# A change to a kernel

A Trainium2 kernel in Tile for eight cores. Each change is traced through the code before it is run; then its result is given, and at the end why.

## The inputs

From the reference program:

~~~python
kernel_name = 'mk_sandwich_d1_jaxref_r8_7ac624'
~~~

The reference program's inputs, by name, type and shape, before any split over the cores:

~~~text
L0_attn_hidden_states: bfloat16 [4, 256, 512]
L0_attn_Wq: bfloat16 [4096, 512]
L0_attn_Wk_down: bfloat16 [256, 512]
L0_attn_Wv_down: bfloat16 [256, 512]
L0_attn_Wk_up: bfloat16 [1024, 256]
L0_attn_Wv_up: bfloat16 [1024, 256]
L0_attn_Wo: bfloat16 [512, 4096]
L0_ffn_gate_w: bfloat16 [16, 512]
L0_ffn_w_gate_up: bfloat16 [16, 256, 512]
L0_ffn_w_down: bfloat16 [16, 512, 128]
L0_ffn_shared_w_gate_up: bfloat16 [1024, 512]
L0_ffn_shared_w_down: bfloat16 [512, 512]
~~~

## The kernel

This version passes the check below.

~~~python
from contextlib import ExitStack
from concourse import mybir
import concourse.bass as bass
from concourse.masks import make_identity
from concourse.libnrt import PhysicalAddress, get_dma_mask_from_physical, logical_to_physical_core_id
BF = mybir.dt.bfloat16
F32 = mybir.dt.float32
ALU = mybir.AluOpType
ACTF = mybir.ActivationFunctionType
AX = mybir.AxisListType
PLAN = """
Qm00 Km0 Qe00/v Qm01 Ke0/v S010 Qe01/a Vm0 R010/v S000 E010/a Qm11 Ve0/v R000/v E000/a S011 Qm10 R011/v Qe11/v
Vm1 E011/a Qe10/v Km1 S111 C00/v Ve1/v Ke1/a S100 Qm20 R111/v E111/a N000/v Qm21 R100/v Qe20/a T000 E100/a
Qm31 Qe21/v X000/v C01/v S200 N011/p O00 Qe31/a R200/v Qm30 E200/a N010/p Y00/v S311 S211 C10/v R311/v W00
N100/p Qe30/a C20/v R211/v E311/a S300 N200/p T100 R300/v S310 X100/a T011 T010 E300/a X011/v O10 T200 X010/v
S210 R310/v O01 X200/v Y10/a S110 C30/v Y01/v O20 E310/a N300/p W10 R110/v E110/a Y20/v T300 W01 X300/v E211/a
C11/v C31/v R210/v N110/p O30 W20 E210/a Y30/v N111/p N311/v W30 N310/v C21/v N211/v T111 N210/v send0/a xch0
T310 X111/v T110 X310/a T210 X110/v T211 X210/v T311 X211/a O11 X311/v O21 z0/v Y11/a O31 L10/v Y21/a W11
Y31/a L20/v p10/p W21 m10/p L30/v x10/v p20/p W31 hn0/v hf0 send1/a xch1 he0/v za1 lg0 fix0/p U04 g10/v th0/a
z1 tab/a g20/v U01 L11/v Bm00 sl04/a U02 sl01/a A04/v Be00/a p11/p L21/v M01/p U00 sl02/a L31/v m11/p A01/v
p21/p x11/v Bm01 sl00/a U03 Be01/a M00/p hn1/v M02/p A00/v hf1 sl03/a fix1/p he1/v A02/v lg1 U14 g11/v th1/a
U10 g21/v sl14/a M03/p A14/v pick/p Bm10 A03/v sl10/a U12 Be10/v M10/v U11 A10/v sl12/a U13 sl11/a M11/v A11/v
Bm11 sl13/a Dp4 Be11/v Dp1 M13/v Dp0 M12/v A13/v Do0 A12/v Dp3 Dp2 Do2 send2/a xch2 Do1 Do4 Do3 z2
"""
EPS = 1e-5
SCALE = 1.0 / (128.0 ** 0.5)
ALL8 = [list(range(8))]
def input_shard_spec():
    return {
        "L0_attn_hidden_states": (("core_a", "core_b"), None, None),
        "L0_attn_Wq": ("hbm", None),
        "L0_attn_Wk_up": ("hbm", None),
        "L0_attn_Wv_up": ("hbm", None),
        "L0_attn_Wo": (None, "hbm"),
        "L0_ffn_w_gate_up": ("hbm", None, None),
        "L0_ffn_w_down": ("hbm", None, None),
        "L0_ffn_shared_w_down": (None, "hbm"),
    }
def phys_of(arm, rank):
    return logical_to_physical_core_id(arm.logical - arm.logical % 8 + rank, arm.node_id_4)
def n_engines(arm, src, dst):
    return bin(get_dma_mask_from_physical(phys_of(arm, src) % 128, phys_of(arm, dst))).count("1")
def route(arm, dst_rank):
    phys = phys_of(arm, dst_rank)
    pa = PhysicalAddress.from_phys(phys, node_id=arm.node_id_4)
    return dict(pid=pa.pnc, routing_id=pa.rid, dma_engine_mask=get_dma_mask_from_physical(int(arm) % 128, phys))
def kernel(tc, ins, outs):
    nc = tc.nc
    x = ins["L0_attn_hidden_states"]
    wq, wkd, wvd = ins["L0_attn_Wq"], ins["L0_attn_Wk_down"], ins["L0_attn_Wv_down"]
    wku, wvu, wo = ins["L0_attn_Wk_up"], ins["L0_attn_Wv_up"], ins["L0_attn_Wo"]
    gw, wgu, wdn = ins["L0_ffn_gate_w"], ins["L0_ffn_w_gate_up"], ins["L0_ffn_w_down"]
    sgu, sdn = ins["L0_ffn_shared_w_gate_up"], ins["L0_ffn_shared_w_down"]
    out = outs[0]
    with tc.sbuf_pool(name="const", bufs=1) as cp, tc.sbuf_pool(name="wts", bufs=1) as wp, \
            tc.sbuf_pool(name="act", bufs=1) as ap, tc.sbuf_pool(name="work", bufs=3) as kp, ExitStack() as stack:
        x_sb = [ap.tile([128, 512], BF, name=f"x_sb{c}") for c in range(2)]
        nc.sync.dma_start(out=x_sb[0][:], in_=x[0, 0:128, :])
        nc.sync.dma_start(out=x_sb[1][:], in_=x[0, 128:256, :])
        gw_nat = wp.tile([16, 512], BF, name="gw_nat")
        nc.gpsimd.dma_start(out=gw_nat[:], in_=gw[:, :])
        own = nc.sync.partition_id() % 2
        wkdT = wp.tile([128, 4, 256], BF, name="wkdT")
        wvdT = wp.tile([128, 4, 256], BF, name="wvdT")
        nc.sync.dma_start_transpose(out=wkdT[:], in_=wkd[:, :])
        nc.sync.dma_start_transpose(out=wvdT[:], in_=wvd[:, :])
        wkuT = wp.tile([128, 2, 512], BF, name="wkuT")
        wvuT = wp.tile([128, 2, 512], BF, name="wvuT")
        wq01 = [wp.tile([128, 4, 512], BF, name=f"wqT{g}") for g in range(2)]
        wq23 = wp.tile([128, 4, 1024], BF, name="wqT23")
        wo_2 = [wp.tile([128, 8, 512], BF, name=f"woT{g}") for g in range(2)]
        wqT = [wq01[0][:], wq01[1][:], wq23[:, :, 0:512], wq23[:, :, 512:1024]]
        woT = [wo_2[g // 2][:, (g % 2) * 4:(g % 2) * 4 + 4, :] for g in range(4)]
        nc.sync.dma_start_transpose(out=wq01[0][:], in_=wq[0:512, :])
        nc.sync.dma_start_transpose(out=wkuT[:], in_=wku[:, :])
        nc.sync.dma_start_transpose(out=wvuT[:], in_=wvu[:, :])
        nc.sync.dma_start_transpose(out=wq01[1][:], in_=wq[512:1024, :])
        nc.sync.dma_start_transpose(out=wq23[:], in_=wq[1024:2048, :])
        for g in range(2):
            nc.sync.dma_start_transpose(out=wo_2[g][:], in_=wo[:, g * 1024:(g + 1) * 1024])
        gwT = wp.tile([128, 4, 16], BF, name="gwT")
        sguT = wp.tile([128, 4, 512], BF, name="sguT")
        sdnT = wp.tile([128, 2, 512], BF, name="sdnT")
        wgu_f = wgu.rearrange("e i h -> (e i) h")
        wdn_f = wdn.rearrange("e h i -> (e h) i")
        wguT = [wp.tile([128, 4, n], BF, name=f"wguT{n}") for n in (1536, 512)]
        wdnT = [wp.tile([128, 1, 2048], BF, name=f"wdnT{n}") for n in range(2)]
        def load_gu(n):
            nc.sync.dma_start_transpose(out=wguT[n][:], in_=wgu_f[n * 1536:1536 + n * 512, :])
        def load_dn(n):
            nc.sync.dma_start_transpose(out=wdnT[n][:], in_=wdn_f[n * 2048:(n + 1) * 2048, :])
        def load_gs():
            for n in range(2):
                nc.sync.dma_start_transpose(out=sguT[:, :, n * 256:(n + 1) * 256], in_=sgu[bass.ds(own * 256 + n * 512, 256), :])
        def load_sdn():
            nc.sync.dma_start_transpose(out=sdnT[:], in_=sdn[:, :])
        load_gu(0)
        ident = cp.tile([128, 128], BF, name="ident")
        make_identity(nc, ident[:])
        mask = cp.tile([128, 256], F32, name="mask")
        nc.gpsimd.memset(mask[:], 0.0)
        nc.gpsimd.affine_select(out=mask[:, 128:256], in_=mask[:, 128:256], compare_op=ALU.is_ge, fill=-1e9,
                                base=0, pattern=[[-1, 128]], channel_multiplier=1)
        iota16 = cp.tile([128, 16], F32, name="iota16")
        nc.gpsimd.iota(out=iota16[:], pattern=[[1, 16]], base=0, channel_multiplier=0,
                       allow_small_or_imprecise_dtypes=True)
        pm = cp.tile([128, 2], F32, name="pm")
        nc.gpsimd.memset(pm[:, 0:1], 0.5)
        nc.gpsimd.memset(pm[:, 1:2], -0.5)
        mhalf = cp.tile([128, 1], F32, name="mhalf")
        nc.gpsimd.memset(mhalf[:], -0.5)
        gid = nc.gpsimd.partition_id() % 2
        nc.gpsimd.remote_dma_hostgen_rebase()
        gath = [ap.tile([128, 8, 256], BF, name=f"gath{c}") for c in range(2)]
        for c in range(2):
            nc.gpsimd.memset(gath[c][:], 0.0)
        epsb = cp.tile([128, 1], F32, name="epsb")
        nc.vector.memset(epsb[:], EPS)
        zeros = cp.tile([128, 512], BF, name="zeros")
        nc.vector.memset(zeros[:], 0.0)
        scr = cp.tile([128, 3], F32, name="scr")
        rank = cp.tile([128, 2], BF, name="rank")
        nc.scalar.activation(out=scr[:, 2:3], in_=epsb[:], func=ACTF.Sqrt)
        vid = nc.vector.partition_id() % 2
        nc.vector.tensor_copy(out=rank[:, 0:1], in_=zeros[:, bass.ds(vid, 1)])
        ET = mybir.EngineType
        order = {ET.PE, ET.DVE, ET.Activation, ET.Pool}
        pp = stack.enter_context(tc.psum_pool(name="ps", bufs=1))
        ms = ExitStack()
        ms.enter_context(tc.manual_schedule(engines=order))
        def bank(c, name):
            return pp.tile([128, 512], F32, name=name, tag=f"y{c}")
        y = [bank(c, f"y{c}") for c in range(2)]
        def wide(name, dt=F32):
            return pp.tile([128, 512], dt, name=name, tag="mm", bufs=4)
        def warm(n):
            wps = wide("wps")
            for _ in range(n):
                nc.tensor.matmul(wps[:], lhsT=zeros[:, 0:128], rhs=zeros[:], start=True, stop=True)
        warm(8)
        st = kp.tile([128, 2, 6], F32, name="x_st")
        mv = kp.tile([128, 2, 2], F32, name="x_mv")
        sd = [kp.tile([128, 1], F32, name="x_sd", bufs=2) for c in range(2)]
        rs = [kp.tile([128, 1], F32, name="x_rs", bufs=2) for c in range(2)]
        xn = [kp.tile([128, 512], BF, name="xn", bufs=2) for c in range(2)]
        xT = ap.tile([128, 4, 256], BF, name="xT")
        def x_stats(c):
            nc.vector.bn_aggr(out=mv[:, c, :], in_=st[:, c, :])
            nc.scalar.activation(out=sd[c][:], in_=mv[:, c, 1:2], func=ACTF.Sqrt, bias=epsb[:])
        def x_norm(c):
            if c:
                nc.vector.reciprocal(out=rs[c][:], in_=sd[c][:])
            nc.vector.tensor_scalar(out=xn[c][:], in0=x_sb[c][:], scalar1=mv[:, c, 0:1], scalar2=rs[c][:],
                                    op0=ALU.subtract, op1=ALU.mult)
        def x_flip(c):
            tp = pp.tile([128, 4, 128], BF, name="tp", tag="mm", bufs=4)
            for k in range(4):
                nc.tensor.transpose(tp[:, k, :], xn[c][:, k * 128:(k + 1) * 128], ident[:])
            eng = nc.vector.tensor_copy if c else nc.scalar.copy
            eng(out=xT[:, :, c * 128:(c + 1) * 128], in_=tp[:])
        nc.vector.bn_stats(out=st[:, 0, :], in_=x_sb[0][:])
        x_stats(0)
        nc.vector.bn_stats(out=st[:, 1, :], in_=x_sb[1][:])
        nc.vector.reciprocal(out=rs[0][:], in_=sd[0][:])
        x_stats(1)
        x_norm(0)
        gwp = pp.tile([128, 4, 16], BF, name="gwp", tag="s", bufs=2)
        for k in range(4):
            nc.tensor.transpose(gwp[:, k, :], gw_nat[:, k * 128:(k + 1) * 128], ident[0:16, 0:16])
        x_flip(0)
        x_norm(1)
        x_flip(1)
        warm(2)
        nc.vector.tensor_copy(out=gwT[:], in_=gwp[:])
        nc.scalar.activation(out=scr[:, 0:1], in_=epsb[:], func=ACTF.Exp)
        mxs = ap.tile([128, 2], F32, name="mxs")
        vxe = ap.tile([128, 2], F32, name="vxe")
        xc = [ap.tile([128, 512], F32, name=f"xc{c}") for c in range(2)]
        nc.gpsimd.tensor_copy(out=mxs[:], in_=mv[:, :, 0])
        nc.gpsimd.tensor_scalar(out=vxe[:], in0=mv[:, :, 1], scalar1=EPS, scalar2=None, op0=ALU.add)
        for c in range(2):
            nc.gpsimd.tensor_scalar(out=xc[c][:], in0=x_sb[c][:], scalar1=mxs[:, c:c + 1], scalar2=None, op0=ALU.subtract)
        iota8 = cp.tile([128, 8], F32, name="iota8")
        nc.gpsimd.tensor_copy(out=iota8[:], in_=iota16[:, bass.ds(gid * 8, 8)])
        cmpT = ap.tile([128, 4, 8, 32], BF, name="cmpT")
        xTv = xT[:].rearrange("p k (m jh jp) -> p k jp jh m", jh=4, jp=2)
        for half in range(2):
            lat = pp.tile([128, 4, 4, 32], F32, name="lat", tag="mm", bufs=4)
            for hq in range(4):
                hk = half * 4 + hq
                for k in range(4):
                    for q in range(4):
                        jp, w = q // 2, q % 2
                        wd = wvdT if w else wkdT
                        nc.tensor.matmul(lat[q * 32:(q + 1) * 32, :, hq, :],
                                         lhsT=wd[:, k, hk * 32:(hk + 1) * 32],
                                         rhs=xTv[:, k, jp], start=(k == 0), stop=(k == 3),
                                         tile_position=(0, q * 32))
            eng = nc.scalar.copy if half else nc.vector.tensor_copy
            eng(out=cmpT[:, :, half * 4:half * 4 + 4, :], in_=lat[:])
        kT = ap.tile([128, 4, 256], BF, name="kT")
        v_sb = ap.tile([128, 2, 512], BF, name="v_sb")
        got = [ap.tile([128, 512], BF, name=f"got{c}") for c in range(3)]
        y_sb = [ap.tile([128, 512], BF, name=f"y_sb{c}") for c in range(3)]
        x1 = ap.tile([128, 2, 512], F32, name="x1")
        x1o = ap.tile([128, 512], F32, name="x1o")
        zx = ap.tile([128, 512], F32, name="zx")
        hn = [ap.tile([128, 512], BF, name=f"hn{c}") for c in range(2)]
        hT = [ap.tile([128, 4, 128], BF, name=f"hT{c}") for c in range(2)]
        mixB = [ap.tile([128, 8, 128], BF, name=f"mixB{c}") for c in range(2)]
        aT = [ap.tile([128, 2, 2, 128], BF, name=f"aT{q}") for q in range(5)]
        t = {}
        n_down = [0]
        def small(name, n=1, dt=F32):
            return kp.tile([128, n], dt, name=name, bufs=2)
        def move(e, out, in_):
            (nc.scalar.copy if e == "a" else nc.vector.tensor_copy)(out=out, in_=in_)
        def ps(tag, shape, dt=F32):
            return pp.tile(shape, dt, name="ps_" + tag, tag=tag, bufs=4 if tag == "mm" else 2)
        def Km(e, hp):
            p = t["K", hp] = ps("mm", [128, 2, 256])
            for i in range(2):
                h = hp * 2 + i
                for c in range(2):
                    nc.tensor.matmul(p[:, i, :], lhsT=wkuT[:, c, h * 128:(h + 1) * 128],
                                     rhs=cmpT[:, c].rearrange("p a b -> p (a b)"), start=(c == 0), stop=(c == 1))
        def Ke(e, hp):
            move(e, kT[:, hp * 2:hp * 2 + 2, :], t["K", hp][:])
        def Vm(e, s):
            p = t["V", s] = ps("mm", [128, 512])
            for c in range(2):
                nc.tensor.matmul(p[:], lhsT=cmpT[:, 2 + c, s * 4:s * 4 + 4, :].rearrange("p a b -> p (a b)"),
                                 rhs=wvuT[:, c, :], start=(c == 0), stop=(c == 1))
        def Ve(e, s):
            move(e, v_sb[:, s, :], t["V", s][:])
        def Qm(e, g, hp):
            if ("q", g) not in t:
                t["q", g] = kp.tile([128, 2, 4, 128], BF, name="qT", bufs=4)
            p = t["Q", g, hp] = ps("mm", [128, 2, 256])
            for i in range(2):
                h = hp * 2 + i
                for k in range(4):
                    nc.tensor.matmul(p[:, i, :], lhsT=wqT[g][:, k, h * 128:(h + 1) * 128], rhs=xT[:, k, :],
                                     start=(k == 0), stop=(k == 3))
        def Qe(e, g, hp):
            move(e, t["q", g][:, :, hp * 2:hp * 2 + 2, :].rearrange("p c i t -> p i c t"),
                 t["Q", g, hp][:].rearrange("p i (c t) -> p i c t", c=2))
        def S(e, g, c, b):
            n, per = 128 * (c + 1), 4 // (c + 1)
            if ("P", g, c) not in t:
                t["P", g, c] = kp.tile([128, 4, n], BF, name="P", tag=f"P{c}", bufs=4)
                t["sum", g, c] = kp.tile([128, 4], F32, name="sums", tag="sums", bufs=8)
                t["max", g, c] = kp.tile([128, 4], F32, name="nmax", tag="nmax", bufs=8)
            p = t["S", g, c, b] = ps("s", [128, per, n])
            for i in range(per):
                nc.tensor.matmul(p[:, i, :], lhsT=t["q", g][:, c, b * per + i, :], rhs=kT[:, g, 0:n], start=True, stop=True)
        def R(e, g, c, b):
            n, per = 128 * (c + 1), 4 // (c + 1)
            sm = t["sm", g, c, b] = kp.tile([128, per, n], F32, name="sm", tag="sm", bufs=6)
            for i in range(per):
                h = b * per + i
                nc.vector.tensor_tensor_reduce(out=sm[:, i, :], in0=t["S", g, c, b][:, i, :], in1=mask[:, 256 - n:256],
                                               scale=-SCALE, scalar=3.0e38, op0=ALU.add, op1=ALU.min,
                                               accum_out=t["max", g, c][:, h:h + 1])
        def E(e, g, c, b):
            per = 4 // (c + 1)
            for i in range(per):
                h = b * per + i
                nc.scalar.activation(out=t["P", g, c][:, h, :], in_=t["sm", g, c, b][:, i, :], func=ACTF.Exp, scale=-1.0,
                                     bias=t["max", g, c][:, h:h + 1], accum_out=t["sum", g, c][:, h:h + 1])
        def C(e, g, c):
            rec = t["rec", g, c] = kp.tile([128, 4], F32, name="rec", tag="rec", bufs=8)
            nc.vector.reciprocal(out=rec[:], in_=t["sum", g, c][:])
        def N(e, g, c, b):
            n, per = 128 * (c + 1), 4 // (c + 1)
            p, rec = t["P", g, c], t["rec", g, c]
            if e == "p":
                hs = slice(b * per, (b + 1) * per)
                r_b = rec[:, hs].rearrange("p (h o) -> p h o", o=1).broadcast_to([128, per, n])
                nc.gpsimd.tensor_tensor(out=p[:, hs, :], in0=p[:, hs, :], in1=r_b, op=ALU.mult)
                return
            for h in range(b * per, (b + 1) * per):
                nc.vector.tensor_scalar(out=p[:, h, :], in0=p[:, h, :], scalar1=rec[:, h:h + 1], scalar2=None, op0=ALU.mult)
        def T(e, g, c, s):
            p = t["T", g, c, s] = ps("mm", [128, 4, 128], BF)
            for h in range(4):
                nc.tensor.transpose(p[:, h, :], t["P", g, c][:, h, s * 128:(s + 1) * 128], ident[:])
        def X(e, g, c, s):
            o = t["PT", g, c, s] = kp.tile([128, 512], BF, name="PT", tag="PT", bufs=6)
            move(e, o[:], t["T", g, c, s][:].rearrange("p h t -> p (h t)"))
        def O(e, g, c):
            p = t["O", g, c] = ps("mm", [128, 512])
            for s in range(c + 1):
                nc.tensor.matmul(p[:], lhsT=v_sb[:, s, g * 128:(g + 1) * 128], rhs=t["PT", g, c, s][:],
                                 start=(s == 0), stop=(s == c))
        def Y(e, g, c):
            o = t["oT", g, c] = kp.tile([128, 512], BF, name="oT", tag="oT", bufs=8)
            move(e, o[:], t["O", g, c][:])
        def W(e, g, c):
            o = t["oT", g, c]
            if g == 3:
                nc.vector.memset(got[c][:, 0:2], 0.0)
            for h in range(4):
                nc.tensor.matmul(y[c][:], lhsT=o[:, h * 128:(h + 1) * 128], rhs=woT[g][:, h, :],
                                 start=(g == 0 and h == 0), stop=(g == 3 and h == 3))
        def send(e, c):
            move(e, y_sb[c][:], t["yp"][:] if c == 2 else y[c][:])
        def xch(e, c):
            ms.close()
            with tc.collective(replica_groups=ALL8, shared_outs=[got[c][:]], sems=1, alternate_barrier_sems=True) as cc:
                (recv,) = cc.sems
                n_inc = set()
                for arm in tc.SwitchCoreId([ET.Pool], n=256):
                    kw = route(arm, arm.logical % 8 ^ 1)
                    n_inc.add(bin(kw["dma_engine_mask"]).count("1"))
                    cc.remote_dma(got[c][:], y_sb[c][:], remote_sem=recv, **kw)
                cc.wait_inc(recv, n_inc.pop(), acquire=[got[c][:]])
            if c == 0:
                load_gs()
            elif c == 1:
                load_gu(1)
                load_sdn()
                load_dn(0)
                load_dn(1)
            ms.enter_context(tc.manual_schedule(engines=order))
        def za(e, c):
            y[c] = bank(c, f"z{c}")
            nc.tensor.matmul(y[c][:], lhsT=ident[:], rhs=y_sb[c][:], start=True, stop=False)
        def z(e, c):
            if e == "v":
                y[c] = ap.tile([128, 512], F32, name=f"zs{c}")
                nc.vector.tensor_tensor(out=y[c][:], in0=y_sb[c][:], in1=got[c][:], op=ALU.add)
                return
            nc.tensor.matmul(t["yo"][:] if c == 2 else y[c][:], lhsT=ident[:], rhs=got[c][:], start=False, stop=True)
        def L1(e, c):
            stz, mvz, ve = small("stz", 6), small("mvz", 2), small("ve")
            t["mvz", c], t["ve", c] = mvz, ve
            nc.vector.bn_stats(out=stz[:], in_=y[c][:])
            nc.vector.bn_aggr(out=mvz[:], in_=stz[:])
            nc.vector.tensor_scalar(out=ve[:], in0=mvz[:, 1:2], scalar1=EPS, scalar2=None, op0=ALU.add)
        def p1(e, c):
            t["rsz", c] = small("rsz")
            nc.gpsimd.tensor_tensor(out=t["rsz", c][:], in0=t["ve", c][:], in1=mhalf[:], op=ALU.pow)
        def L2(e, c):
            t["cov", c] = small("cov")
            nc.vector.tensor_tensor_reduce(out=zx[:], in0=y[c][:], in1=xc[c][:], scale=2.0 / 512, scalar=0.0,
                                           op0=ALU.mult, op1=ALU.add, accum_out=t["cov", c][:])
        def L3(e, c):
            u, rsz = small("u"), t["rsz", c]
            t["v1e", c] = small("v1e")
            nc.vector.scalar_tensor_tensor(out=u[:], in0=t["mvz", c][:, 1:2], scalar=rsz[:], in1=t["cov", c][:],
                                           op0=ALU.mult, op1=ALU.add)
            nc.vector.scalar_tensor_tensor(out=t["v1e", c][:], in0=u[:], scalar=rsz[:], in1=vxe[:, c:c + 1],
                                           op0=ALU.mult, op1=ALU.add)
        def p2(e, c):
            t["rs1", c] = small("rs1")
            nc.gpsimd.tensor_tensor(out=t["rs1", c][:], in0=t["v1e", c][:], in1=mhalf[:], op=ALU.pow)
        def m1(e, c):
            t["m1", c] = small("m1")
            nc.gpsimd.tensor_mul(out=t["m1", c][:], in0=t["mvz", c][:, 0:1], in1=t["rsz", c][:])
        def x1_(e, c):
            nc.vector.scalar_tensor_tensor(out=x1[:, c, :], in0=y[c][:], scalar=t["rsz", c][:], in1=xc[c][:],
                                           op0=ALU.mult, op1=ALU.add)
        def hn_(e, c):
            nc.vector.tensor_scalar(out=hn[c][:], in0=x1[:, c, :], scalar1=t["m1", c][:], scalar2=t["rs1", c][:],
                                    op0=ALU.subtract, op1=ALU.mult)
        def fix(e, c):
            shz = small("shz")
            nc.gpsimd.tensor_sub(out=shz[:], in0=t["m1", c][:], in1=mxs[:, c:c + 1])
            nc.gpsimd.tensor_scalar(out=x1[:, c, :], in0=x1[:, c, :], scalar1=shz[:], scalar2=None, op0=ALU.subtract)
        def pick(e):
            nc.gpsimd.tensor_copy(out=x1o[:], in_=x1[:, bass.ds(gid, 1), :].rearrange("p a d -> p (a d)"))
        def hf(e, c):
            p = t["h", c] = ps("s", [128, 4, 128], BF)
            for k in range(4):
                nc.tensor.transpose(p[:, k, :], hn[c][:, k * 128:(k + 1) * 128], ident[:])
        def he(e, c):
            move(e, hT[c][:], t["h", c][:])
        def lg(e, c):
            p = t["lg", c] = ps("s", [128, 16])
            for k in range(4):
                nc.tensor.matmul(p[:], lhsT=hT[c][:, k, :], rhs=gwT[:, k, :], start=(k == 0), stop=(k == 3))
        def g1(e, c):
            m8, i8 = small("m8", 8), small("i8", 8, mybir.dt.uint32)
            dlt, i8f = small("dlt"), small("i8f", 2)
            t["dlt", c], t["i8f", c] = dlt, i8f
            nc.vector.max(out=m8[:], in_=t["lg", c][:])
            nc.vector.max_index(out=i8[:], in_max=m8[:], in_values=t["lg", c][:])
            nc.vector.tensor_sub(out=dlt[:], in0=m8[:, 0:1], in1=m8[:, 1:2])
            nc.vector.tensor_copy(out=i8f[:], in_=i8[:, 0:2])
        def th(e, c):
            t["th", c] = small("th")
            nc.scalar.activation(out=t["th", c][:], in_=t["dlt", c][:], func=ACTF.Tanh, scale=0.5)
        def g2(e, c):
            c12, mix, mx2, mxb = small("c12", 2), small("mix", 8), small("mx2", 8), small("mxb", 8, BF)
            t["mix", c] = mxb
            nc.vector.tensor_scalar(out=c12[:], in0=pm[:], scalar1=t["th", c][:], scalar2=0.5, op0=ALU.mult, op1=ALU.add)
            for i, o in enumerate((mix, mx2)):
                nc.vector.tensor_scalar(out=o[:], in0=iota8[:], scalar1=t["i8f", c][:, i:i + 1], scalar2=c12[:, i:i + 1],
                                        op0=ALU.is_equal, op1=ALU.mult)
            nc.vector.tensor_add(out=mxb[:], in0=mix[:], in1=mx2[:])
        def tab(e):
            nc.scalar.activation(out=scr[:, 1:2], in_=epsb[:], func=ACTF.Silu)
        def Bm(e, c, n):
            p = t["B", c, n] = ps("mm", [128, 4, 128])
            for i in range(4):
                nc.tensor.matmul(p[:, i, :], lhsT=t["mix", c][:, n * 4 + i:n * 4 + i + 1].broadcast_to([128, 128]), rhs=ident[:],
                                 start=True, stop=True)
        def Be(e, c, n):
            move(e, mixB[c][:, n * 4:n * 4 + 4, :], t["B", c, n][:])
        def U(e, c, q):
            p = t["U", c, q] = pp.tile([128, 4, 128], F32, name="us", tag="y0") if q == 4 else ps("mm", [128, 4, 128])
            w = sguT[:] if q == 4 else wguT[q // 3][:, :, (q % 3) * 512:(q % 3) * 512 + 512]
            for j in range(4):
                src = j if q == 4 else (0, 2, 1, 3)[j]
                for k in range(4):
                    nc.tensor.matmul(p[:, j, :], lhsT=w[:, k, src * 128:(src + 1) * 128], rhs=hT[c][:, k, :],
                                     start=(k == 0), stop=(k == 3))
        def sl(e, c, q):
            o = t["sl", c, q] = kp.tile([128, 2, 128], BF, name="sl", bufs=6)
            nc.scalar.activation(out=o[:], in_=t["U", c, q][:, 0:2, :], func=ACTF.Silu)
        def M(e, c, q):
            s = t["sl", c, q]
            eng = nc.gpsimd if e == "p" else nc.vector
            eng.tensor_tensor(out=s[:], in0=s[:], in1=mixB[c][:, 2 * q:2 * q + 2, :], op=ALU.mult)
        def A(e, c, q):
            slot = vid if c else 1 - vid
            nc.vector.tensor_tensor(out=aT[q][:, :, bass.ds(slot, 1), :].rearrange("p n a t -> p n (a t)"),
                                    in0=t["U", c, q][:, 2:4, :], in1=t["sl", c, q][:], op=ALU.mult)
        def down(key, c, slot, q, n_done=[0, 0]):
            if key not in t:
                t[key] = bank(c, key)
                n_done[slot] = 0
            for n in range(2):
                w = sdnT[:, n, :] if q == 4 else wdnT[q // 2][:, 0, (q % 2 * 2 + n) * 512:(q % 2 * 2 + n + 1) * 512]
                n_done[slot] += 1
                nc.tensor.matmul(t[key][:], lhsT=aT[q][:, n, slot, :], rhs=w, start=(n_done[slot] == 1),
                                 stop=(slot == 0 and n_done[slot] == 10))
        def Dp(e, q):
            down("yp", 0, 0, q)
        def Do(e, q):
            if ("yo") not in t:
                nc.vector.memset(got[2][:, 0:2], 0.0)
            down("yo", 1, 1, q)
        fns = dict(Km=Km, Ke=Ke, Vm=Vm, Ve=Ve, Qm=Qm, Qe=Qe, S=S, R=R, E=E, C=C, N=N, T=T, X=X, O=O, Y=Y, W=W, send=send,
                   xch=xch, za=za, z=z, L1=L1, p1=p1, L2=L2, L3=L3, p2=p2, m1=m1, hf=hf, he=he, lg=lg, g1=g1,
                   th=th, g2=g2, tab=tab, U=U, sl=sl, Bm=Bm, Be=Be, M=M, A=A, Dp=Dp, Do=Do, fix=fix, pick=pick, x1=x1_, hn=hn_)
        for op in PLAN.split():
            op, _, e = op.partition("/")
            name = max((f for f in fns if op.startswith(f)), key=len)
            n0_ = nc.get_next_instruction_name()
            fns[name](e, *(int(d) for d in op[len(name):]))
            print("OPMAP", op, n0_, nc.get_next_instruction_name(), flush=True)
        nc.scalar.activation(out=scr[:, 2:3], in_=epsb[:], func=ACTF.Sqrt)
        y2 = t["yo"]
        for c in range(2):
            nc.vector.memset(gath[c][:, 0, 0:2], 0.0)
        stf = kp.tile([128, 6], F32, name="stf")
        mvf = kp.tile([128, 2], F32, name="mvf")
        nmf, sdf, rsf = small("nmf"), small("sdf"), small("rsf")
        cen = [ap.tile([128, 256], F32, name=f"cen{c}") for c in range(2)]
        res_t = ap.tile([128, 2, 256], BF, name="res")
        res = [res_t[:, c, :] for c in range(2)]
        nc.vector.bn_stats(out=stf[:], in_=y2[:])
        nc.vector.bn_aggr(out=mvf[:], in_=stf[:])
        nc.scalar.activation(out=sdf[:], in_=mvf[:, 1:2], func=ACTF.Sqrt, bias=epsb[:])
        nc.vector.tensor_scalar(out=nmf[:], in0=mvf[:, 0:1], scalar1=-1.0, scalar2=None, op0=ALU.mult)
        nc.vector.tensor_scalar(out=cen[0][:], in0=y2[:, 0:256], scalar1=mvf[:, 0:1], scalar2=None, op0=ALU.subtract)
        nc.scalar.activation(out=cen[1][:], in_=y2[:, 256:512], func=ACTF.Identity, bias=nmf[:])
        nc.vector.reciprocal(out=rsf[:], in_=sdf[:])
        for c in range(2):
            nc.vector.scalar_tensor_tensor(out=res[c], in0=cen[c][:], scalar=rsf[:],
                                           in1=x1o[:, c * 256:(c + 1) * 256], op0=ALU.mult, op1=ALU.add)
        ms.close()
        PIECES = [(c, slice(a * 64, a * 64 + 64)) for c in range(2) for a in range(2)]
        with tc.collective(replica_groups=ALL8, shared_outs=[g_[:] for g_ in gath], sems=4, alternate_barrier_sems=True) as cc:
            for arm in tc.SwitchCoreId([ET.Pool], n=256):
                r = arm.logical % 8
                if r:
                    for i, (c, rows) in enumerate(PIECES):
                        cc.remote_dma(gath[c][rows, r, :], res_t[rows, c, :], remote_sem=cc.sems[i], **route(arm, 0))
                else:
                    cc.wait_entry_barrier(synchronizes=[g_[:] for g_ in gath])
                    for i, (c, rows) in enumerate(PIECES):
                        cc.wait_inc(cc.sems[i], sum(n_engines(arm, s, 0) for s in range(1, 8)), acquire=[gath[c][rows]])
        outv = out.rearrange("b (a p) d -> p (b a) d", a=2)
        nc.scalar.dma_start(out=outv[:, 0, :], in_=res_t[:].rearrange("p c d -> p (c d)"))
        for c, rows in PIECES:
            nc.sync.dma_start(out=outv[rows, 1:8, c * 256:(c + 1) * 256], in_=gath[c][rows, 1:8, :])
~~~

## The check

Each version is built for the chip and then run in the instruction-level simulator with its race detector on. The run must end, and the outputs must be finite and agree with the reference within bounds. A version can fail by a data race, a semaphore race, a deadlock, NaN or inf, wrong values, a read of memory that it has not written, or a refusal by the build. The simulator fills memory that was never written with NaN and refuses most reads of bytes that still belong to an earlier tile. Tile gives a tile its slot at its first write; tiles of one tag take their slots in the order in which the code first writes them, while other ready work may be reordered; a deadlock over slots is found when the kernel is built.

## Change 1, to the kernel above

~~~diff
--- before.py
+++ after.py
@@ -9,18 +9,18 @@
 ACTF = mybir.ActivationFunctionType
 AX = mybir.AxisListType
 PLAN = """
-Qm00 Km0 Qe00/v Qm01 Ke0/v S010 Qe01/a Vm0 R010/v S000 E010/a Qm11 Ve0/v R000/v E000/a S011 Qm10 R011/v Qe11/v
-Vm1 E011/a Qe10/v Km1 S111 C00/v Ve1/v Ke1/a S100 Qm20 R111/v E111/a N000/v Qm21 R100/v Qe20/a T000 E100/a
-Qm31 Qe21/v X000/v C01/v S200 N011/p O00 Qe31/a R200/v Qm30 E200/a N010/p Y00/v S311 S211 C10/v R311/v W00
-N100/p Qe30/a C20/v R211/v E311/a S300 N200/p T100 R300/v S310 X100/a T011 T010 E300/a X011/v O10 T200 X010/v
-S210 R310/v O01 X200/v Y10/a S110 C30/v Y01/v O20 E310/a N300/p W10 R110/v E110/a Y20/v T300 W01 X300/v E211/a
-C11/v C31/v R210/v N110/p O30 W20 E210/a Y30/v N111/p N311/v W30 N310/v C21/v N211/v T111 N210/v send0/a xch0
-T310 X111/v T110 X310/a T210 X110/v T211 X210/v T311 X211/a O11 X311/v O21 z0/v Y11/a O31 L10/v Y21/a W11
-Y31/a L20/v p10/p W21 m10/p L30/v x10/v p20/p W31 hn0/v hf0 send1/a xch1 he0/v za1 lg0 fix0/p U04 g10/v th0/a
-z1 tab/a g20/v U01 L11/v Bm00 sl04/a U02 sl01/a A04/v Be00/a p11/p L21/v M01/p U00 sl02/a L31/v m11/p A01/v
-p21/p x11/v Bm01 sl00/a U03 Be01/a M00/p hn1/v M02/p A00/v hf1 sl03/a fix1/p he1/v A02/v lg1 U14 g11/v th1/a
-U10 g21/v sl14/a M03/p A14/v pick/p Bm10 A03/v sl10/a U12 Be10/v M10/v U11 A10/v sl12/a U13 sl11/a M11/v A11/v
-Bm11 sl13/a Dp4 Be11/v Dp1 M13/v Dp0 M12/v A13/v Do0 A12/v Dp3 Dp2 Do2 send2/a xch2 Do1 Do4 Do3 z2
+Qm00 Km0 Qe00/v Qm01 Ke0/a S010 Qe01/a Vm1 R010/v S000 E010/a Qm11 Ve1/v R000/v E000/a Qm10 Qe11/v S011 S111
+R011/v Qe10/a Vm0 E011/a Km1 C00/v Ve0/v N000/p S100 Qm20 R111/v Ke1/a E111/a R100/v Qm21 Qe20/v E100/a Qm30
+C01/v Qe21/v N011/p S200 C10/v Qe30/a T000 N010/p R200/v Qm31 E200/a N100/p X000/v T011 Qe31/v T010 S310 O00
+X010/a X011/v S300 R310/v Y00/a T100 O01 E310/a R300/v W00 X100/v E300/a C20/v Y01/v S211 N200/p S210 O10
+R211/v W01 E211/a C30/v R210/v N300/p T200 S110 Y10/a X200/v S311 R110/v E210/a T300 O20 W10 X300/v E110/a
+Y20/v C21/v O30 R311/v N210/p W20 Y30/a C11/v N211/v E311/a N110/p N111/v W30 C31/v N311/v T211 send0/a xch0
+T110 N310/v T111 X211/v X110/a T210 X111/v T311 X210/a T310 O11 X311/a X310/v O21 z0/v Y11/a O31 L10/v Y21/a
+W11 Y31/a L20/v p10/p W21 m10/p L30/p x10/v p20/p W31 hn0/v hf0 send1/a xch1 he0/v za1 lg0 fix0/p U02 g10/v
+th0/a z1 tab/a g20/p U04 L11/v Bm01 sl02/a U00 sl04/a Be01/a L21/v p11/p M02/p A04/v U01 sl00/a L31/p m11/p
+A02/v p21/p x11/v Bm00 sl01/a U03 Be00/a hn1/v M00/p M01/v hf1 A01/v sl03/a fix1/p he1/v A00/v lg1 U14 g11/v
+th1/a U10 g21/p sl14/a M03/p A14/v pick/p Bm10 A03/v sl10/a U12 Be10/v M10/v U11 A10/v sl12/a U13 sl11/a M11/v
+A11/v Bm11 sl13/a Dp4 Be11/a Do1 M13/v Dp1 M12/v A13/v Dp0 A12/v Dp3 Dp2 Do3 send2/a xch2 Do2 Do0 Do4 z2
 """
 EPS = 1e-5
 SCALE = 1.0 / (128.0 ** 0.5)
@@ -346,11 +346,12 @@
             nc.vector.tensor_tensor_reduce(out=zx[:], in0=y[c][:], in1=xc[c][:], scale=2.0 / 512, scalar=0.0,
                                            op0=ALU.mult, op1=ALU.add, accum_out=t["cov", c][:])
         def L3(e, c):
+            eng = nc.gpsimd if e == "p" else nc.vector
             u, rsz = small("u"), t["rsz", c]
             t["v1e", c] = small("v1e")
-            nc.vector.scalar_tensor_tensor(out=u[:], in0=t["mvz", c][:, 1:2], scalar=rsz[:], in1=t["cov", c][:],
+            eng.scalar_tensor_tensor(out=u[:], in0=t["mvz", c][:, 1:2], scalar=rsz[:], in1=t["cov", c][:],
                                            op0=ALU.mult, op1=ALU.add)
-            nc.vector.scalar_tensor_tensor(out=t["v1e", c][:], in0=u[:], scalar=rsz[:], in1=vxe[:, c:c + 1],
+            eng.scalar_tensor_tensor(out=t["v1e", c][:], in0=u[:], scalar=rsz[:], in1=vxe[:, c:c + 1],
                                            op0=ALU.mult, op1=ALU.add)
         def p2(e, c):
             t["rs1", c] = small("rs1")
@@ -392,13 +393,14 @@
             t["th", c] = small("th")
             nc.scalar.activation(out=t["th", c][:], in_=t["dlt", c][:], func=ACTF.Tanh, scale=0.5)
         def g2(e, c):
+            eng = nc.gpsimd if e == "p" else nc.vector
             c12, mix, mx2, mxb = small("c12", 2), small("mix", 8), small("mx2", 8), small("mxb", 8, BF)
             t["mix", c] = mxb
-            nc.vector.tensor_scalar(out=c12[:], in0=pm[:], scalar1=t["th", c][:], scalar2=0.5, op0=ALU.mult, op1=ALU.add)
+            eng.tensor_scalar(out=c12[:], in0=pm[:], scalar1=t["th", c][:], scalar2=0.5, op0=ALU.mult, op1=ALU.add)
             for i, o in enumerate((mix, mx2)):
-                nc.vector.tensor_scalar(out=o[:], in0=iota8[:], scalar1=t["i8f", c][:, i:i + 1], scalar2=c12[:, i:i + 1],
+                eng.tensor_scalar(out=o[:], in0=iota8[:], scalar1=t["i8f", c][:, i:i + 1], scalar2=c12[:, i:i + 1],
                                         op0=ALU.is_equal, op1=ALU.mult)
-            nc.vector.tensor_add(out=mxb[:], in0=mix[:], in1=mx2[:])
+            eng.tensor_add(out=mxb[:], in0=mix[:], in1=mx2[:])
         def tab(e):
             nc.scalar.activation(out=scr[:, 1:2], in_=epsb[:], func=ACTF.Silu)
         def Bm(e, c, n):
~~~

### Trace

1. Hunk 1 rewrites PLAN: the order of Q/K/V, scores, softmax, transposes, output projection, gate and FFN steps. It touches PSUM tags `mm` (4), `s` (2), `y0`, `y1` (1 each), and SBUF tags `PT` (6), `sm` (6), `sl` (6), `oT` (8), and moves some evacuations between DVE and ACT. Hunk 2 lets `L3` run on Pool (`u`, `v1e`). Hunk 3 lets `g2` run on Pool (`c12`, `mix`, `mx2`, `mxb`).

2. Is every step still present once? Scores: 010 000 011 111 100 200 310 300 211 210 110 311, twelve, and R and E run in that same order. N has 000 011 010 100 200 300 210 211 110 111 311 310, twelve. T and X have twelve each. Qm and Qe have eight each. W is 00 01 10 20 30 11 21 31. Bm and Be have four each, M has eight, A has ten, Dp is 4 1 0 3 2 and Do is 1 3 2 0 4. No `t[...]` key is missing.

3. Is anything read before its writer in the attention start? `S010` needs heads 0 and 1 of q0 (`Qe00`) and `kT[:,0]` (`Ke0`); both precede it. `S000` follows `Qe01`. `S111` needs `Qe11`, heads 2 and 3, and that stands two entries before it. `S100` needs all four heads; `Qe10/a` is in the second line ahead of it. `S200` follows `Ke1`, `Qe20`, `Qe21`. `S310` follows `Qe30` and reads heads 0 and 1 only; `S300` follows `Qe31`. `Vm1` now runs before `Vm0`: `O00` reads `v_sb[:,0]` after `Ve0`, and `O01` reads both slices after both. Closed.

4. Softmax. `C01` follows `E010` and `E011`; `C10` follows `E100`; `C20` follows `E200`; `C21` follows `E211` and `E210`; `C11` follows `E111` and `E110`; `C31` follows `E310` and `E311`. `T011` reads columns 128:256 of all heads, so it needs both N011 and N010; both stand before it. `T211` follows N210 and N211. `T110` follows N110/p and N111/v. `T311` stands after `N310/v`, which moved past `xch0` but still precedes it. Each P tag holds four tiles for four groups, so none is recycled.

5. PSUM slots for `mm`, counted as tiles with a reader still ahead in the plan. Start: Q00, K0 = 2; Qe00 leaves 1; Q01 = 2; Ke0, Qe01 leave 0; V1, Q11 = 2; Ve1, then Q10 = 2. Middle: T011, T010, O00 = 3; X010, X011, Y00 leave 0; T100, O01 = 2. Across `xch0`: T211, T110, T111 = 3; X211, X110 leave 1; T210 = 2, X111 = 1, T311 = 2, X210 = 1, T310 = 2, O11 = 3. No write needs a fifth slot before a reader.

6. `mm` in the FFN: U02, B01, U00 = 3; Be01 = 2; U01 = 3; A02 = 2; B00 = 3; U03 = 4 (U00, U01, B00, U03). Could the fourth stall? Four buffers exist, and `Be00/a` comes next. A01 and A00 leave U03; U10 = 2, B10 = 3, A03 = 2, U12 = 3, Be10 = 2, U11 = 3, A10 = 2, U13 = 3, A11 = 2, B11 = 3. The peak of four just fits.

7. Tag `s`: S011 and S111 are written back to back. S010 and S000 already have R010 and R000 ahead, so this makes two. R011 frees one before S100. S310 and S300 are two, S211 and S210 are two, then S110 and S311 are two. hf0, lg0, hf1 and lg1 are each preceded by their predecessor's reader. Closed.

8. Single-slot banks. `y0`: the projection tile ends at `send0`; U04 ends at A04, ahead of U14; U14 ends at A14, ahead of Dp4 which allocates `yp`. `y1`: the projection tile ends at `send1`, then z1, whose readers are L11, L21 and x11, all before Do1 allocates `yo`. The first Do is now Do1, ahead of A12 and A13: does it read an unwritten half of `aT[1]`? A01 and A11 both precede it, and they fill slots `1 - vid` and `vid`. Do3 follows A03 and A13; Do2 follows A02 and A12. Dp3 and Dp2 likewise.

9. Accumulation flags follow call counts: `n_done[slot] == 1` starts the bank at Dp4 and Do1; the tenth `yp` matmul, in Dp2, has stop, and `send2` follows. `yo` stays open until `z2` with `stop=True`, last in the plan. For y, W00 and W01 start and W30 and W31 close. `yp` and `yo` are in different banks, so one start flag cannot clear the other's bits; the Trainium skill's PSUM page limits that clearing to one bank.

10. SBUF rotation. `PT`: the first six (000 010 011 100 200 300) are read by O30 at the latest, before X211. The next six are 211 110 111 210 311 310, exactly six. `sl`: 02 04 00 01 03 14 fill six; sl10 needs one, and A02 is far ahead. `oT` has eight tiles for eight slots. In `sm`, each E trails its R closely.

11. Remote exchange: the memset of `got[2]` is in the first Do, before `xch2`; those of `got[0]` and `got[1]` are in W30 and W31 before their exchanges. `U03` reads `wguT[1]` after `load_gu(1)` in `xch1`; U04 reads `sguT` after `load_gs` in `xch0`. Waits and counts in `xch` are unaltered.

12. L3 on Pool. Operands are `mvz`, `rsz`, `cov`, `vxe`, `u`, `v1e`: all SBUF, which GPSIMD can reach; no PSUM operand. Order: L20/v, p10/p, m10/p, L30/p, p20/p, so cov and rsz exist before it and rs1 after. For c=1: L21/v, p11/p, L31/p, p21/p. The GPSIMD page says Pool instructions do not order different cores, but u is read on the same partitions its core wrote, and Tile tracks the dependence. Whether Pool takes `scalar_tensor_tensor` is not stated by the Trainium skill; nothing printed refuses it.

13. g2 on Pool. `pm`, `th`, `i8f`, `iota8`, `c12`, `mix`, `mx2`, `mxb` are SBUF. The PSUM logits are read only in g1, which stays on DVE. th0 and g10 precede g20/p; Bm01 follows it. M02/p waits on Be01, on Bm01, on g20, and Pool's order is g20, p11, M02: no cycle. For c=1: g11, th1, g21/p, then M03/p, Bm10. Do the M steps find their mix columns? M02 reads 4:6 after Be01, M00 and M01 read 0:4 after Be00, M03 reads 6:8 from Be01; M13 and M12 follow Be11. `Be` writes SBUF from either ACT or DVE, both legal.

14. `fix0/p` rewrites x1 after `hn0/v` read it, fix1 after hn1, and `pick` follows both. x11 writes the c=1 slice after p11. No stale read.

15. Weighing: every producer precedes its readers in plan order, and each tag fits its slots in that order, so no queue cycle follows. The riskiest new access is the Pool `scalar_tensor_tensor` in L3; its operands being SBUF tiles from `small(...)` and `vxe` closes the memory side, leaving only opcode support unstated. The early Do1 closes on A01 and A11 standing before it. The forecast is a pass, with a small residue for a build refusal.

Verdict before the run: it passes the check (chance of passing: 84 in 100).

### Result

The version was refused by the build.

~~~text
ValueError: I-1378: Engine Pool is invalid for TensorScalarPtr instruction. Must be DVE. A scalar_tensor_tensor runs only on the Vector engine (DVE), and the compiler refuses the program. Use nc.vector.scalar_tensor_tensor
~~~

## Trying a fix

The message refuses `scalar_tensor_tensor` on Pool. In change 1, `L3` gained `eng = nc.gpsimd if e == "p" else nc.vector`, its two calls became `eng.scalar_tensor_tensor`, and PLAN names `L30/p` and `L31/p`, so both channels hit the rule. Step 12 left just this operation open. The repair has to keep `L3` on Pool and still give `u = var * rsz + cov` and `v1e = u * rsz + vxe`. All addends are one column wide, so each fits as `scalar2` of a `tensor_scalar`; `fix` already runs that call on Pool with a pointer scalar in the passing kernel. Returning to `nc.vector` would also build, but would undo the move. The other `scalar_tensor_tensor` calls, in `x1_` and the tail, name `nc.vector`; `g2` uses only `tensor_scalar` and `tensor_add`.

~~~diff
--- before.py
+++ after.py
@@ -350,7 +350,7 @@
             u, rsz = small("u"), t["rsz", c]
             t["v1e", c] = small("v1e")
-            eng.scalar_tensor_tensor(out=u[:], in0=t["mvz", c][:, 1:2], scalar=rsz[:], in1=t["cov", c][:],
+            eng.tensor_scalar(out=u[:], in0=t["mvz", c][:, 1:2], scalar1=rsz[:], scalar2=t["cov", c][:],
                                            op0=ALU.mult, op1=ALU.add)
-            eng.scalar_tensor_tensor(out=t["v1e", c][:], in0=u[:], scalar=rsz[:], in1=vxe[:, c:c + 1],
+            eng.tensor_scalar(out=t["v1e", c][:], in0=u[:], scalar1=rsz[:], scalar2=vxe[:, c:c + 1],
                                            op0=ALU.mult, op1=ALU.add)
         def p2(e, c):
~~~

Both lines keep their operands, multiply-then-add order, tiles and instruction count, so no slot or plan order changes. `rsz`, `cov` and `vxe` are float32 columns in SBUF. What is new is two pointer scalars in one Pool `tensor_scalar`; `g2/p` needs the same form, with `is_equal`, and the refusal may have hidden a second one there. The recounted slots of `mm`, `s`, `PT` and `sl` fit, so a pass is the likelier outcome. Chance of passing: 86 in 100.

The patched version passed the check.

The pass confirms that Pool takes `tensor_scalar` with two per-partition scalars, in `L3` and in `g2`, and that no second fault showed behind the refusal; the patched version was not run on a chip. The patch cures the fault and gives up no part of the change: `L30/p` and `L31/p` stay on Pool. No run tested the two edited lines singly, nor the alternative of returning them to `nc.vector`. No other printed place needs mending.

## Why change 1 failed

The rule comes from the build: `scalar_tensor_tensor` belongs to the Vector engine alone, wherever its operands lie. Before the change both calls in `L3` were written on `nc.vector` outright, so the engine letter in PLAN could not move them. With `/p` for both values of `c`, four such instructions named Pool; the build does not say which of the four it met.

On a chip. The build refuses this version, so no program exists and nothing reaches a chip.

The trace in hindsight. Step 12 went wrong. It found the exact place, asked whether Pool takes `scalar_tensor_tensor`, wrote "nothing printed refuses it", and then let the absence of a refusal stand in for support. Step 15 called it the riskiest new access, closed the memory side and left "only opcode support unstated", yet forecast a pass.

The printed code gave a warning, not a proof. In the passing kernel every `scalar_tensor_tensor` (`L3`, `x1_`, the final `res`) is on `nc.vector`, while Pool is used for `tensor_scalar`, `tensor_tensor`, `tensor_copy` and the like. `fix` runs `nc.gpsimd.tensor_scalar` with one per-partition scalar, which supports half of what `g2` needs on Pool and says nothing for `scalar_tensor_tensor`.

The recounts that decide the new order, in steps 5, 6, 8 and 10, hold: the `mm` peak is four, the two sixes of `PT` fit, and Do1 follows A01 and A11. The move of `g2` in step 13 stands unchanged in the patched version, which passed.

To carry over. When an elementwise step is moved from `nc.vector` to `nc.gpsimd`, check each opcode's engine as well as its operands' memory: `scalar_tensor_tensor` is refused on Pool, while `tensor_scalar` with two float32 per-partition scalars in SBUF and the ops used here (`mult`, `add`, `is_equal`) is accepted, and with the same two ops it computes the same when the third operand is `[128, 1]`.
